# A change to a kernel

A Trainium2 kernel in raw Bass. Each change is traced through the code before it is run; then its result is given, and at the end why.

## The inputs

From the reference program:

~~~python
kernel_name = 'mk_vit_tower_postln_d1_tok_img768_r4_d856a1'
~~~

The reference program's inputs, by name, type and shape:

~~~text
x: float32 [16, 3, 96, 96]
L0_tok_pl_w: float32 [192, 3, 16, 16]
L0_tok_pl_b: float32 [192]
L0_tok_pl_dw: float32 [192, 1, 3, 3]
L0_tok_pl_pw: float32 [192, 192, 1, 1]
L0_tok_pl_pwb: float32 [192]
L0_tok_pg_w1: float32 [192, 768, 1, 1]
L0_tok_pg_b1: float32 [192]
L0_tok_pg_dw: float32 [192, 1, 3, 3]
L0_tok_pg_pw: float32 [192, 192, 1, 1]
L0_tok_pg_pwb: float32 [192]
L0_tok_pg_w2: float32 [192, 192, 1, 1]
L0_tok_pg_b2: float32 [192]
L0_tok_alpha: float32 [1, 192, 1, 1]
L0_tok_f1_dw: float32 [192, 1, 3, 3]
L0_tok_f1_pw: float32 [192, 192, 1, 1]
L0_tok_f1_pwb: float32 [192]
L0_tok_f2_dw: float32 [192, 1, 3, 3]
L0_tok_f2_pw: float32 [192, 192, 1, 1]
L0_tok_f2_pwb: float32 [192]
L0_tok_f3_dw: float32 [192, 1, 3, 3]
L0_tok_f3_pw: float32 [192, 192, 1, 1]
L0_tok_f3_pwb: float32 [192]
L0_tok_ln_g: float32 [192]
L0_tok_ln_b: float32 [192]
L0_tok_cls: float32 [1, 1, 192]
L0_attn_proj_w: float32 [192, 192]
L0_attn_proj_b: float32 [192]
L0_ffn_v_w: float32 [192]
L0_ffn_v_b: float32 []
L0_ffn_gate_w: float32 [192, 8]
L0_ffn_gate_b: float32 [8]
L0_ffn_w1: float32 [8, 192, 768]
L0_ffn_b1: float32 [8, 768]
L0_ffn_w2: float32 [8, 768, 192]
L0_ffn_b2: float32 [8, 192]
L0_ffn_out_w: float32 [2, 192]
L0_ffn_out_b: float32 [192]
L0_ffn_bk_scale: float32 [192]
~~~

## The kernel

This version passes the check below. Parts that the changes do not touch are left out, as marked.

~~~python
from contextlib import ExitStack
import numpy as np
import concourse.bass as bass
from concourse import mybir
F32 = mybir.dt.float32
F32R = mybir.dt.float32r
I32 = mybir.dt.int32
ALU = mybir.AluOpType
ACT = mybir.ActivationFunctionType
AX = mybir.AxisListType
P = 128
B, CIN, PATCH, G = 16, 3, 16, 6
NPX = G * G * B
HPX = NPX // 2
HB = B // 2
D = 192
DB = D - P
KP = CIN * PATCH * PATCH
KT = KP // P
TOK = NPX + B
NT = -(-TOK // P)
LAST = NPX - (NT - 1) * P
SEQ = G * G + 1
E, F = 8, 768
FK = F // P
EPS = 1e-5
K1 = NPX + 1
XW = 2 * P
S = (2 * K1 + E * (P - 1)) // P
NEAR = 2
SPEC = 64 + E + 1
CEN, LGT = D + 1, 2 * D + 1
TW = LGT + E + 1
PE_TAPS = [(-1, 0), (-1, -1), (-1, 1)]
PE_HELPS = [(0, 1), (1, 0), (1, 1), (2, 0), (2, 1)]
TAPS = [(0, 0)] + [(dy, dx) for dy in (-1, 0, 1) for dx in (-1, 0, 1) if (dy, dx) != (0, 0)]
V = {}
# ... lines 38 to 42 left out
NVEC = _n
R_TRI, R_ONE, R_THR, R_IOTA, R_VALID = 0, 2 * P, 3 * P, 3 * P + E * E * NT, 3 * P + E * E * NT + S * (E - 1)
R_HOME, R_SPARE = R_VALID + NT * E, R_VALID + NT * E + 2 * NT
R_COL, R_OFF = R_SPARE + S, R_SPARE + S + NEAR * P
R_POW = R_OFF + NT
NROUTE = R_POW + S
def tower(nc, x, vec, rows, had, w1t, plw, pw, projw, cls, ident, layout, route, w1, b1, w2, b2, outw, xd, yd, out):
    with ExitStack() as ctx:
        def sb(name, shape, dt=F32):
            return ctx.enter_context(nc.sbuf_tensor(name, shape, dt))
        def sem(name):
            return ctx.enter_context(nc.semaphore(name))
        ps = ctx.enter_context(nc.psum_tensor("ps", [P, 8, 512], F32))
# ... lines 56 to 77 left out
        diag_s = sb("diag_s", [P, 18 * P])
        diag = diag_s[:].rearrange("p (f t m k) -> p f t m k", f=3, t=2, m=3)
        zt = w1t_s[:].rearrange("p k c -> p (k c)")[:, 0:NT * D].rearrange("p (t d) -> p t d", t=NT)
        sent = sb("sent", [P, 2, NT, XW])
# ... lines 82 to 98 left out
        zero = sb("zero", [P, XW])
# ... lines 100 to 104 left out
        rk = sb("rk", [P, NT, E])
        sc = sb("sc", [P, 4, NT])
        comb = sb("comb", [P, NT, E])
        combp = sb("combp", [P, NT, SPEC])
        tri = sb("tri", [P, 3, P], F32R)
        pick = sb("pick", [P, NT, E])
# ... lines 111 to 113 left out
        slot = sb("slot", [P, NT, E])
        slot_sum = sb("slot_sum", [P, NT])
        slots = sb("slots", [P, 2, NT], I32)
        tile_cmp = sb("tile_cmp", [1, S, E - 1])
        tile_f = sb("tile_f", [1, S])
        tile_e = sb("tile_e", [1, 2], I32)
        word_f = sb("word_f", [1, 2])
        slot_f = sb("slot_f", [P, 2, NT])
        part = sb("part", [P, 2, NT, E])
        wslot = sb("wslot", [P, 2, NT])
        home_f = sb("home_f", [P, S])
        home = sb("home", [P, S], I32)
        warm = sb("warm", [P, 1])
        vt = sb("vt", [P, NT, P // HB])
        w1_s = sb("w1_s", [P, E, 2, F])
        w1_flat = w1_s[:].rearrange("p e t f -> p (e t f)")
        w2_s = sb("w2_s", [P, E, FK, D])
        w2_flat = w2_s[:].rearrange("p e k d -> p (e k d)")
        xg = arena[:, 0:S * XW].rearrange("p (i c) -> p i c", i=S)
        oh = arena[:, S * XW:S * XW + NEAR * NT * P].rearrange("p (i t s) -> p i t s", i=NEAR, t=NT)
        convf = conv[:].rearrange("p a t c -> p (a t c)")
        hT = convf[:, 0:2 * F].rearrange("p (r f) -> p r f", r=2)
        w1_cur = convf[:, 2 * F + 2 * XW:6 * F + 2 * XW].rearrange("p (r f) -> p r f", r=2)
        xs = convf[:, 2 * F:2 * F + 2 * XW].rearrange("p (r c) -> p r c", r=2)
        yg = diag_s[:, 0:NT * 2 * D].rearrange("p (t w d) -> p t w d", t=NT, w=2)
        vseq = sb("vseq", [64, SEQ])
        ar = sb("ar", [64, SEQ, 2])
        tr = sb("tr", [64, SEQ + 2, 2])
        sw = sb("sw", [64, 2, 2])
        phi = sb("phi", [B, SEQ, 2])
        zz = sb("zz", [B, 6, SEQ])
# ... lines 145 to 149 left out
        d_id = sem("ld_id")
        d_had, d_vec, d_plw, d_pw, d_misc, d_proj, d_ffn, d_cls, d_rows, d_route, d_w1, d_w2 = [
            sem("ld_" + n) for n in ("had", "vec", "plw", "pw", "misc", "proj", "ffn", "cls", "rows", "route", "w1", "w2")]
        d_x = [sem(f"ld_x{k}") for k in range(4)]
        d_clear = sem("slots_cleared")
        d_sent = sem("rows_sent")
        d_xg = [sem(f"ld_slots{k}") for k in range(5)]
        d_yd = sem("y_stored")
        d_yg = [sem(f"ld_y{t}") for t in range(NT)]
        d_out = sem("stored")
        diag_rdy = sem("diag_rdy")
        mid_tap = sem("mid_tap")
        tap_mm = sem("tap_mm")
# ... lines 163 to 172 left out
        v_done = sem("v_done")
# ... lines 174 to 196 left out
        home_rdy = sem("home_rdy")
# ... lines 198 to 204 left out
        slots_rdy = sem("slots_rdy")
        tile_e_rdy = sem("tile_e_rdy")
        comb_rdy = sem("comb_rdy")
# ... lines 208 to 219 left out
        y_rdy = sem("y_rdy")
# ... lines 221 to 225 left out
        def vcol(name, i=0, rows=slice(0, P)):
            return vecs[rows, V[name] + i:V[name] + i + 1]
        A, LO, HI = slice(0, P), slice(0, DB), slice(DB, P)
# ... lines 229 to 242 left out
        xg_ps = ps[:, 4, 0:XW]
        y_ps = (ps[:, 5, 0:D], ps[:, 6, 0:D])
        spec_ps = [ps[:, b, o:o + D] for b, o in ((7, 0), (7, D), (4, 0), (4, D), (0, 0))]
        pieces = ((NEAR, NEAR + 1), (NEAR + 1, NEAR + 2), (NEAR + 2, 8), (8, S))
        def load_y(queue, t):
            w = min(P, K1 - t * P)
            row = 1 + 2 * t * P
            queue.dma_start(yg[0:w, t, :, :],
                            yd[row:row + 2 * w, :].rearrange("(p c) d -> p c d", c=2)).then_inc(d_yg[t], 16)
        block = ctx.enter_context(nc.Block())
        @block.sync
        def _(sp):
            sp.dma_start(had_s[:], had).then_inc(d_had, 16)
            sp.dma_start(embed[:, :, 0:D], plw).then_inc(d_plw, 16)
            for g in range(2):
                for kh in range(2):
                    ks = slice(kh * KT // 2, (kh + 1) * KT // 2)
                    sp.dma_start(x_s[:, ks, g * HPX:(g + 1) * HPX], x[g, :, ks, :]).then_inc(d_x[2 * g + kh], 16)
            sp.dma_start(pw_s[:], pw).then_inc(d_pw, 16)
            sp.dma_start(layout_s[:], layout).then_inc(d_misc, 16)
            sp.dma_start(route_s[:], route).then_inc(d_route, 16)
            sp.wait_ge(w1_zero, 1)
            for e in range(E):
                sp.dma_start(w1_s[:, e, 0, :], w1[e, 0:P, :]).then_inc(d_w1, 16)
                sp.dma_start(w1_s[LO, e, 1, :], w1[e, P:D, :]).then_inc(d_w1, 16)
                sp.dma_start(w2_s[:, e, :, :], w2[e]).then_inc(d_w2, 16)
            sp.dma_start(w1_s[DB:DB + 1, :, 1, :], b1).then_inc(d_w1, 16)
            sp.wait_ge(zeroed, 1)
            sp.dma_start(xd.rearrange("(i p) c -> p i c", p=P),
                         zero[:].unsqueeze(1).to_broadcast([P, S, XW])).then_inc(d_clear, 16)
            sp.wait_ge(d_sent, 16 * 2 * NT)
            for k, (a, b) in enumerate(pieces):
                sp.dma_start(xg[:, a:b, :], xd[a * P:b * P, :].rearrange("(i p) c -> p i c", p=P)).then_inc(d_xg[k], 16)
            sp.dma_start(xg[:, 0:NEAR, D:XW],
                         xd[0:NEAR * P, D:XW].rearrange("(i p) c -> p i c", p=P)).then_inc(d_xg[len(pieces)], 16)
            sp.wait_ge(d_yd, 16 * S)
            for t in (0, 2, NT - 1):
                load_y(nc.sync, t)
            for t in (0, 2, NT - 1):
                sp.wait_ge(fin_rdy, t + 1)
                w = min(P, TOK - P * t)
                sp.dma_start(out[t * P:t * P + w, :], zt[0:w, t, :]).then_inc(d_out, 16)
            sp.wait_ge(d_out, 16 * NT)
        def spectral(pool):
            n = 4
            pool.wait_ge(vseq_rdy, 2)
            for i in range(SEQ):
                nc.gpsimd.tensor_tensor(sw[:, 0, :], tr[:, i, :], tr[:, i + 1, :], ALU.add).then_inc(p_done, 1)
                nc.gpsimd.tensor_tensor(sw[:, 1, :], ar[:, i, :], tr[:, i + 1, ::-1], ALU.mult).then_inc(p_done, 1)
                n += 2
                pool.wait_ge(p_done, n)
                nc.gpsimd.tensor_tensor(tr[:, i + 2, :], sw[:, 0, :], sw[:, 1, :], ALU.add).then_inc(p_done, 1)
                n += 1
                pool.wait_ge(p_done, n)
            def link(ins):
                nonlocal n
                ins.then_inc(p_done, 1)
                n += 1
                pool.wait_ge(p_done, n)
            link(nc.gpsimd.tensor_scalar(wi[:, 0:2], tr[0:B, SEQ + 1, :], 2.0 ** -60, None, ALU.mult))
            link(nc.gpsimd.tensor_tensor(wi[:, 2:4], wi[:, 0:2], wi[:, 0:2], ALU.mult))
            link(nc.gpsimd.tensor_tensor(wi[:, 4:5], wi[:, 2:3], wi[:, 3:4], ALU.add))
            link(nc.gpsimd.tensor_tensor(wi[:, 5:6], wi[:, 4:5], neghalf[0:B, NT:NT + 1], ALU.pow))
            link(nc.gpsimd.tensor_copy(phi[:], tr[32:32 + B, SEQ:0:-1, :]))
            th = tr[0:B, 1:SEQ + 1, :]
            link(nc.gpsimd.tensor_tensor(zz[:, 0, :], th[:, :, 0], phi[:, :, 0], ALU.mult))
            link(nc.gpsimd.tensor_tensor(zz[:, 1, :], th[:, :, 1], phi[:, :, 1], ALU.mult))
            link(nc.gpsimd.tensor_tensor(zz[:, 2, :], th[:, :, 0], phi[:, :, 1], ALU.mult))
            link(nc.gpsimd.tensor_tensor(zz[:, 3, :], th[:, :, 1], phi[:, :, 0], ALU.mult))
            link(nc.gpsimd.tensor_tensor(zz[:, 0, :], zz[:, 0, :], zz[:, 1, :], ALU.subtract))
            link(nc.gpsimd.tensor_tensor(zz[:, 1, :], zz[:, 2, :], zz[:, 3, :], ALU.add))
            link(nc.gpsimd.tensor_scalar(wi[:, 6:8], wi[:, 0:2], wi[:, 5:6], 2.0 ** -60, ALU.mult, ALU.mult))
            link(nc.gpsimd.tensor_scalar(zz[:, 2, :], zz[:, 0, :], wi[:, 6:7], None, ALU.mult))
            link(nc.gpsimd.tensor_scalar(zz[:, 3, :], zz[:, 1, :], wi[:, 7:8], None, ALU.mult))
            link(nc.gpsimd.tensor_scalar(zz[:, 4, :], zz[:, 1, :], wi[:, 6:7], None, ALU.mult))
            link(nc.gpsimd.tensor_scalar(zz[:, 5, :], zz[:, 0, :], wi[:, 7:8], None, ALU.mult))
            link(nc.gpsimd.tensor_tensor(ft[:, 0, :], zz[:, 5, :], zz[:, 4, :], ALU.subtract))
            link(nc.gpsimd.tensor_tensor(ft[:, 1, :], zz[:, 2, :], zz[:, 3, :], ALU.add))
            pool.wait_ge(combt_rdy, 1)
            link(nc.gpsimd.tensor_scalar(ft[:], ft[:], 10.0, -10.0, ALU.min, ALU.max))
            for f in range(2):
                r = slice(32 * f, 32 * f + B)
                mask = id_s[0:B, 0:B]
                for g in range(2):
                    nc.gpsimd.tensor_tensor(
                        gm[r, g * HPX:(g + 1) * HPX].rearrange("p (n b) -> p n b", b=HB),
                        ft[:, f, 1:SEQ].unsqueeze(2).to_broadcast([B, SEQ - 1, HB]),
                        mask[:, g * HB:(g + 1) * HB].unsqueeze(1).to_broadcast([B, SEQ - 1, HB]),
                        ALU.mult).then_inc(bk_rdy, 1)
                nc.gpsimd.tensor_tensor(gm[r, NPX:TOK], ft[:, f, 0:1].to_broadcast([B, B]), mask,
                                        ALU.mult).then_inc(bk_rdy, 1)
        @block.gpsimd
        def _(pool):
# ... lines 336 to 373 left out
            def inverse_root(k, grp):
                ts = (slice(0, 2), slice(2, NT))[grp]
                pool.wait_ge(var_rdy, k + 1)
                nc.gpsimd.tensor_tensor(rstd[:, ts], var[:, ts], neghalf[:, ts], ALU.pow).then_inc(rstd_rdy, 1)
# ... lines 378 to 390 left out
            pool.wait_ge(base_rdy, 3)
            nc.gpsimd.tensor_scalar(base[:], base[:], bsum[:, 0:1], None, ALU.subtract).then_inc(base_rdy, 1)
            pool.wait_ge(base_rdy, 4)
            nc.gpsimd.tensor_scalar(shared[:, :], shared[:, :], bsum[:, 1:2], None, ALU.subtract).then_inc(base_rdy, 1)
            pool.wait_ge(base_rdy, 5)
            for k, (c, ts, done) in enumerate(((0, slice(0, 2), 2), (1, slice(0, 2), 4), (0, slice(2, NT), 7),
                                               (1, slice(2, NT), 10))):
                if k:
                    pool.wait_ge(root_rdy, k)
                pool.wait_ge(sq_rdy, done)
                nc.gpsimd.tensor_tensor(root[:, c, ts], sq[:, c, ts], neghalf[:, ts], ALU.pow).then_inc(root_rdy, 1)
            pool.wait_ge(d_clear, 16)
            pool.wait_ge(padded, 11)
            pool.wait_ge(copied, 2 * NT)
            pool.wait_ge(slots_rdy, 2)
            for t in range(NT):
                w = min(P, K1 - t * P)
                for c in range(2):
                    nc.gpsimd.indirect_dma_start(
                        out=xd, out_offset=bass.IndirectOffsetOnAxis(ap=slots[0:w, c, t:t + 1], axis=0),
                        in_=sent[0:w, c, t, :], in_offset=None).then_inc(d_sent, 16)
            pool.wait_ge(d_sent, 16 * 2 * NT)
            spectral(pool)
            pool.wait_ge(home_rdy, 1)
            for i in range(S):
                pool.wait_ge(y_rdy, i + 1)
                nc.gpsimd.indirect_dma_start(
                    out=yd, out_offset=bass.IndirectOffsetOnAxis(ap=home[:, i:i + 1], axis=0),
                    in_=xg[:, i, 0:D], in_offset=None).then_inc(d_yd, 16)
            pool.wait_ge(d_yd, 16 * S)
            inverse_root(0, 0)
            inverse_root(1, 1)
        @block.scalar
        def _(act):
            act.dma_start(w1t_s[:], w1t).then_inc(d_had, 16)
# ... lines 426 to 428 left out
            act.dma_start(projb_s[:], projw[0:1, 2 * D:3 * D]).then_inc(d_proj, 16)
            act.dma_start(cls_s[LAST:LAST + B, :], cls.to_broadcast([B, D])).then_inc(d_cls, 16)
            act.dma_start(rowb[:], rows[0:1, 0:2 * D + E].to_broadcast([P, 2 * D + E])).then_inc(d_rows, 16)
            act.wait_ge(ow_zero, 2)
            bk_row = rows[0:1, 2 * D + E:3 * D + E]
            for f in range(2):
                act.dma_start(ow[32 * f:32 * f + B, :], outw[f:f + 1, :].to_broadcast([B, D])).then_inc(d_ffn, 16)
                act.dma_start(bkr[32 * f:32 * f + B, :], bk_row.to_broadcast([B, D])).then_inc(d_ffn, 16)
            act.dma_start(ow[64:64 + E, :], b2).then_inc(d_ffn, 16)
            act.dma_start(ow[SPEC - 1:SPEC, :], rows[0:1, 3 * D + E:4 * D + E]).then_inc(d_ffn, 16)
# ... lines 439 to 447 left out
            def px(g):
                return slice(g * HPX, (g + 1) * HPX)
            def embed_out(g):
                for t in range(3):
                    act.wait_ge(emb_mm, 3 * g + t + 1)
                    nc.scalar.activation(act_a[:, t, px(g)], ps[:, 4 * g + t, 0:HPX], ACT.Gelu,
                                         bias=vcol("bias1", t)).then_inc(gelu1, 1)
                    act.wait_ge(gelu1, 3 * g + t + 1)
                    middle_tap(g, t, A, V["dw1"])
            def middle_tap(g, t, rows_, taps):
                nc.scalar.activation(act_b[rows_, t, px(g)], act_a[rows_, t, px(g)], ACT.Identity,
                                     scale=vecs[rows_, taps + 9 * t + 4:taps + 9 * t + 5]).then_inc(mid_tap, 1)
            def evacuate(n, bank, dst, rows_, func, bias, scale=1.0):
                act.wait_ge(pw_mm, n)
                nc.scalar.activation(dst, ps[rows_, bank, 0:HPX], func, bias=bias, scale=scale).then_inc(pw_ev, 1)
            def branches(g):
                b, n = 4 * g, 6 * g
                evacuate(n + 1, b + 2, loc[:, 2, px(g)], A, ACT.Gelu, vcol("bias2", 2))
                evacuate(n + 2, b + 1, loc[HI, 1, px(g)], HI, ACT.Gelu, vcol("bias2", 1, HI))
                evacuate(n + 3, b, loc[:, 0, px(g)], A, ACT.Identity, vcol("bias2", 0))
                evacuate(n + 4, b + 1, loc[LO, 1, px(g)], LO, ACT.Identity, vcol("bias2", 1, LO))
                if g == 0:
                    act.wait_ge(gates, 1)
                evacuate(n + 5, b + 2, glob[:, 0, px(g)], A, ACT.Identity, gate[:, 6:7], gate[:, 2:3])
                evacuate(n + 6, b + 3, glob[LO, 1, px(g)], LO, ACT.Identity, gate[LO, 7:8], gate[LO, 3:4])
            def fusion(f, g):
                n, b = 12 + 4 * f + 2 * g, 4 * g
                fn = ACT.Relu if f < 2 else ACT.Identity
                evacuate(n + 1, b, act_a[:, 0, px(g)], A, fn, vcol("fb", 2 * f))
                evacuate(n + 2, b + 1, act_a[LO, 1, px(g)], LO, fn, vcol("fb", 2 * f + 1, LO))
                if f == 0:
                    act.wait_ge(pw_ev, n + 2)
                    for t, rows_ in ((0, A), (1, LO)):
                        middle_tap(g, t, rows_, V["dwf"] + 18)
# ... lines 482 to 506 left out
            def square(c, t, src, rows_):
                nc.scalar.activation(sq_out[rows_, c, t, :], src, ACT.Square, scale=scale,
                                     accum_out=sq[rows_, c, t:t + 1]).then_inc(sq_rdy, 1)
# ... lines 510 to 521 left out
            act.wait_ge(lg_max, 1)
            nc.scalar.activation(comb[:], lg[:], ACT.Exp).then_inc(lg_exp, 1)
            act.wait_ge(zeroed, 1)
            nc.scalar.activation(warm[:], zero[:, 0:1], ACT.Gelu_apprx_tanh)
            def take_rows(i):
                act.wait_ge(xg_mm, i + 1)
                if i >= 2:
                    act.wait_ge(p1_mm, i - 1)
                nc.scalar.copy(xs[:, i % 2, :], xg_ps).then_inc(xs_rdy, 1)
            def first_gelu(i):
                act.wait_ge(p1_mm, i + 1)
                if i >= 2:
                    act.wait_ge(p2_mm, i - 1)
                nc.scalar.activation(hT[:, i % 2, :], p1_ps[i % 2], ACT.Gelu_apprx_tanh).then_inc(hT_rdy, 1)
            take_rows(0)
            for i in range(S):
                if i + 1 == NEAR:
                    first_gelu(i)
                if i + 1 < S:
                    take_rows(i + 1)
                if i + 1 != NEAR:
                    first_gelu(i)
            act.wait_ge(d_yd, 16 * S)
            row = 1 + 2 * (K1 - 1)
            act.dma_start(yg[LAST + 1:LAST + B, NT - 1, :, :].rearrange("p c d -> p (c d)"),
                          yd[row:row + 2, :].rearrange("(o c) d -> o (c d)", o=1).to_broadcast([B - 1, 2 * D])
                          ).then_inc(d_yg[NT - 1], 16)
            for t in (1, 3):
                load_y(nc.scalar, t)
            for t in (1, 3):
                act.wait_ge(fin_rdy, t + 1)
                act.dma_start(out[t * P:(t + 1) * P, :], zt[:, t, :]).then_inc(d_out, 16)
        @block.vector
        def _(dve):
            n = 0
            def own(ins):
                nonlocal n
                n += 1
                ins.then_inc(v_done, 1)
                return n
            def link(ins):
                dve.wait_ge(v_done, own(ins))
            nc.vector.memset(zero[:], 0.0).then_inc(zeroed, 1)
            nc.vector.memset(ones[:], 1.0).then_inc(zeroed, 1)
            nc.vector.memset(unit[:], 0.0).then_inc(unit_rdy, 1)
# ... lines 567 to 577 left out
                def rect(buf, g, t, rows_, dy, dx, sy, sx):
                    y0, y1, x0, x1 = max(0, -dy), G - max(0, dy), max(0, -dx), G - max(0, dx)
                    v = buf[rows_, t, g * HPX:(g + 1) * HPX].rearrange("p (y x) -> p y x", y=G)
                    return v[:, y0 + sy:y1 + sy, (x0 + sx) * HB:(x1 + sx) * HB]
# ... lines 582 to 653 left out
            def norm_stats(src, tiles):
                for t, rows_ in tiles:
                    own(nc.vector.bn_stats(stats[rows_, t, :], src(t, rows_)))
                dve.wait_ge(v_done, n)
                for t, rows_ in tiles:
                    own(nc.vector.bn_aggr(mv[rows_, t, :], stats[rows_, t, :]))
                dve.wait_ge(v_done, n)
                ts = slice(tiles[0][0], tiles[-1][0] + 1)
                nc.vector.tensor_scalar(var[:, ts], mv[:, ts, 1], EPS, None, ALU.add).then_inc(var_rdy, 1)
# ... lines 663 to 671 left out
            def per_token(c):
                return root[:, c, :].unsqueeze(2).to_broadcast([P, NT, E + 1])
# ... lines 674 to 683 left out
            nc.vector.tensor_tensor(vt[:], lgv[:, :, E:E + 1].to_broadcast([P, NT, P // HB]),
                                    blk_s.unsqueeze(1).to_broadcast([P, NT, P // HB]), ALU.mult).then_inc(vt_rdy, 1)
            dve.wait_ge(v_done, n)
            cand = lg[:].unsqueeze(2).to_broadcast([P, NT, E, E])
            for e in range(E):
# ... lines 689 to 694 left out
            own(nc.vector.tensor_reduce(sc[:, 0, :], lg[:], AX.X, ALU.max))
            dve.wait_ge(v_done, n)
            link(nc.vector.tensor_reduce(rk[:], lgt[:], AX.X, ALU.add))
            dve.wait_ge(d_route, 16)
            nc.vector.scalar_tensor_tensor(out=pickr[:], in0=rk[:], scalar=1.5,
                                           in1=route_s[:, R_VALID:R_VALID + NT * E].rearrange("p (t e) -> p t e", t=NT),
                                           op0=ALU.is_lt, op1=ALU.mult).then_inc(pick_rdy, 1)
            own(nc.vector.tensor_scalar(pick[:], rk[:], 1.5, None, ALU.is_lt))
            nc.vector.tensor_tensor(lg[:], lg[:], sc[:, 0, :].unsqueeze(2).to_broadcast([P, NT, E]),
                                    ALU.subtract).then_inc(lg_max, 1)
            dve.wait_ge(lg_exp, 1)
            link(nc.vector.tensor_tensor(comb[:], pick[:], comb[:], ALU.mult))
            link(nc.vector.tensor_reduce(sc[:, 1, :], comb[:], AX.X, ALU.add))
            link(nc.vector.reciprocal(sc[:, 2, :], sc[:, 1, :]))
            link(nc.vector.tensor_tensor(comb[:], comb[:], sc[:, 2, :].unsqueeze(2).to_broadcast([P, NT, E]), ALU.mult))
            dve.wait_ge(padded, 11)
            nc.vector.tensor_copy(combp[:, :, 64:64 + E], comb[:]).then_inc(comb_rdy, 1)
            dve.wait_ge(rank_mm, 1)
            link(nc.vector.tensor_tensor(
# ... lines 714 to 719 left out
            link(nc.vector.tensor_tensor(slot[:], slot[:], pick[:], ALU.mult))
            nc.vector.tensor_reduce(slots[:, 0, :], slot[:], AX.X, ALU.max).then_inc(slots_rdy, 1)
            link(nc.vector.tensor_reduce(slot_sum[:], slot[:], AX.X, ALU.add))
            dve.wait_ge(slots_rdy, 1)
            nc.vector.tensor_tensor(slots[:, 1, :], slot_sum[:], slots[:, 0, :], ALU.subtract).then_inc(slots_rdy, 1)
            dve.wait_ge(slots_rdy, 2)
            link(nc.vector.tensor_tensor(slot_f[:], slots[:], route_s[:, R_OFF:R_OFF + NT].unsqueeze(1).to_broadcast(
                [P, 2, NT]), ALU.add))
# ... lines 728 to 741 left out
            def stage_w1(i):
                expert = words[i // (S // 2)] >> (3 * (i % (S // 2))) & (E - 1)
                if i >= 2:
                    dve.wait_ge(p1_mm, i - 1)
                nc.vector.tensor_copy(w1_cur[:, i % 2, :],
                                      w1_flat[:, bass.ds(expert * (2 * F), 2 * F)]).then_inc(w1_cur_rdy, 1)
            stage_w1(0)
            for i in range(1, NEAR):
                for t in range(NT):
                    own(nc.vector.tensor_scalar(oh[:, i, t, :], column[i], slot_f[:, 1, t:t + 1], None, ALU.is_equal))
                dve.wait_ge(v_done, n)
                for t in range(NT):
                    nc.vector.scalar_tensor_tensor(out=oh[:, i, t, :], in0=column[i], scalar=slot_f[:, 0, t:t + 1],
                                                   in1=oh[:, i, t, :], op0=ALU.is_equal,
                                                   op1=ALU.add).then_inc(near_rdy, 1)
                stage_w1(i)
            dve.wait_ge(slots_rdy, 2)
            for c in range(2):
                link(nc.vector.tensor_tensor(part[:, c, :, :], slot[:],
                                             slots[:, c, :].unsqueeze(2).to_broadcast([P, NT, E]), ALU.is_equal))
                link(nc.vector.tensor_tensor(part[:, c, :, :], part[:, c, :, :], comb[:], ALU.mult))
                own(nc.vector.tensor_reduce(wslot[:, c, :], part[:, c, :, :], AX.X, ALU.add))
            dve.wait_ge(d_ffn, 16 * 7)
            nc.vector.tensor_tensor(ow[:], ow[:], bkr[:], ALU.mult).then_inc(ow_rdy, 1)
            dve.wait_ge(v_mm, 1)
            for r, order in ((slice(0, 32), slice(None)), (slice(32, 64), slice(None, None, -1))):
                own(nc.vector.tensor_scalar(vseq[r, order], v_ps[r, :], vcol("v_b", 0, r), 3.0, ALU.add, ALU.min))
            dve.wait_ge(v_done, n)
            link(nc.vector.tensor_scalar(vseq[:], vseq[:], -3.0, -2.0, ALU.max, ALU.add))
            nc.vector.tensor_copy(ar[:, :, 1], vseq[:]).then_inc(vseq_rdy, 1)
            nc.vector.tensor_scalar(ar[:, :, 0], vseq[:], -1.0, None, ALU.mult).then_inc(vseq_rdy, 1)
            dve.wait_ge(combt_mm, 1)
            nc.vector.tensor_copy(gm[:], combt_ps[:, 0:TOK]).then_inc(combt_rdy, 1)
            link(nc.vector.memset(zt[HI, NT - 1, :], 0.0))
            for i in range(S):
                if i == NEAR:
                    for k in range(len(pieces) + 1):
                        dve.wait_ge(d_xg[k], 16)
                    link(nc.vector.scalar_tensor_tensor(
                        out=home_f[:], in0=xg[:, :, D + 1], scalar=0.0, in1=route_s[:, R_SPARE:R_SPARE + S],
                        op0=ALU.is_equal, op1=ALU.mult))
                    nc.vector.tensor_tensor(home[:], home_f[:], xg[:, :, D + 1], ALU.add).then_inc(home_rdy, 1)
                if i + 2 < S:
                    stage_w1(i + 2)
                dve.wait_ge(p2_mm, i + 1)
                nc.vector.tensor_copy(xg[:, i, 0:D], y_ps[i % 2]).then_inc(y_rdy, 1)
            def zt_src(t, r):
                return zt[r, t, :]
            q = NT - 1
            token_rows = full[:q] + [(q, slice(0, TOK - q * P))]
            def combine(tiles):
                for t, r in tiles:
                    dve.wait_ge(d_yg[t], 16 if t < q else 32)
                    for c in range(2):
                        dve.wait_ge(v_done, n)
                        own(nc.vector.scalar_tensor_tensor(out=zt[r, t, :], in0=yg[r, t, c, :],
                                                           scalar=wslot[r, c, t:t + 1], in1=zt[r, t, :],
                                                           op0=ALU.mult, op1=ALU.add))
                dve.wait_ge(v_done, n)
            def last_norm(tiles, k):
                dve.wait_ge(rstd_rdy, k)
                for t, r in tiles:
                    nc.vector.tensor_scalar(zt[r, t, :], zt[r, t, :], mv[r, t, 0:1], rstd[r, t:t + 1],
                                            ALU.subtract, ALU.mult).then_inc(fin_rdy, 1)
            dve.wait_ge(spec_mm, 1)
            dve.wait_ge(copied, NT)
# ... lines 808 to 816 left out
        def _(pe):
# ... lines 818 to 826 left out
            def embed_half(g):
                for m in range(3):
                    for k in range(KT):
                        if m == 0:
                            pe.wait_ge(d_x[2 * g + k // (KT // 2)], 16)
                        if m == 1 and k == 0 and g == 0:
                            pe.wait_ge(had_cp, 4)
                        last = mm(ps[:, 4 * g + m, 0:HPX], embed[:, k, m * P:(m + 1) * P],
                                  x_s[:, k, g * HPX:(g + 1) * HPX], start=(k == 0), stop=(k == KT - 1))
                    last.then_inc(emb_mm, 1)
            def pointwise(conv_, src, g, bank, ka_tile, m, orows):
                c = slice(g * HPX, (g + 1) * HPX)
                mm(ps[orows, bank, 0:HPX], pw_s[:, conv_, 0, m], src[:, ka_tile, c], start=True, stop=False)
                mm(ps[orows, bank, 0:HPX], pw_s[:, conv_, 1, m], src[:, 1, c],
                   start=False, stop=True).then_inc(pw_mm, 1)
            MA, MB = slice(0, P), slice(P, D)
            def branches(g):
                b = 4 * g
                pe.wait_ge(dw_done, 3 * g + 3)
                pointwise(1, act_b, g, b + 2, 2, MA, A)
                pointwise(1, act_b, g, b + 1, 2, MB, HI)
                pointwise(0, act_b, g, b, 0, MA, A)
                pointwise(0, act_b, g, b + 1, 0, MB, LO)
                pe.wait_ge(pw_ev, 6 * g + 4)
                pointwise(2, loc, g, b + 2, 2, MA, A)
                pointwise(2, loc, g, b + 3, 2, MB, LO)
            def fusion(f, g):
                b = 4 * g
                src = act_b
                pe.wait_ge(dw_done, 6 + 4 * f + 2 * g + 2)
                pointwise(3 + f, src, g, b, 0, MA, A)
                pointwise(3 + f, src, g, b + 1, 0, MB, LO)
            def taps(f, g):
                if f == 0:
                    pe.wait_ge(mixed, 2 * g + 2)
                elif f == 1:
                    pe.wait_ge(pw_ev, 12 + 2 * g + 2)
                else:
                    pe.wait_ge(mixed, 4 + 2 * g + 2)
                pe.wait_ge(diag_rdy, 6 * (f + 1))
                for t, rows_ in ((0, A), (1, LO)):
                    tap_sums((act_a, act_a, glob)[f], g, t, rows_, diag[:, f, t], 4 * g + 2 + t)
            def tap_sums(src, g, t, rows_, mats, bank):
                v = src[rows_, t, g * HPX:(g + 1) * HPX].rearrange("p (y x) -> p y x", y=G)
                o = ps[rows_, bank, 0:HPX].rearrange("p (y x) -> p y x", y=G)
                for m, (dy, dx) in enumerate(PE_TAPS):
                    x0, x1 = max(0, -dx), G - max(0, dx)
                    last = mm(o[:, 1:G, x0 * HB:x1 * HB], mats[rows_, m, 0:rows_.stop],
                              v[:, 0:G - 1, (x0 + dx) * HB:(x1 + dx) * HB],
                              start=(m == 0), stop=(m == len(PE_TAPS) - 1))
                last.then_inc(tap_mm, 1)
# ... lines 878 to 917 left out
            def token_rows(tiles, part):
                for t in tiles:
                    c = slice(t * P, min((t + 1) * P, NPX))
                    o, done = (cen_ps[t], cen_mm) if part.start == 0 else (tok_ps[t], tok_mm)
                    mm(o[tok_rows[t]], act_b[:, 0, c], wt[:, 0, part], start=True, stop=False)
                    mm(o[tok_rows[t]], act_b[:, 1, c], wt[:, 1, part], start=False, stop=True).then_inc(done, 1)
# ... lines 924 to 948 left out
            def pick_rows(i):
                pe.wait_ge(near_rdy, (i + 1) * NT)
                if i:
                    pe.wait_ge(xs_rdy, i)
                for c in range(2):
                    for t in range(NT):
                        last = mm(xg_ps[:, c * P:(c + 1) * P], ht[:, t, c * P:(c + 1) * P], oh[:, i, t, :],
                                  start=(t == 0), stop=(t == NT - 1))
                last.then_inc(xg_mm, 1)
            pe.wait_ge(padded, 11)
            pe.wait_ge(copied, NT)
            pick_rows(0)
            pe.wait_ge(comb_rdy, 1)
            for t in range(NT):
                last = nc.tensor.transpose(combt_ps[:, t * P:(t + 1) * P], combp[:, t, :], id_s[:])
            last.then_inc(combt_mm, 1)
            pe.wait_ge(tile_e_rdy, 1)
            words = [nc.tensor.value_load(tile_e[0:1, k:k + 1], min_val=0, max_val=E ** (S // 2) - 1) for k in range(2)]
            pe.wait_ge(d_w2, 16 * E)
            def turn_rows(i):
                for k, (a, b) in enumerate(pieces):
                    if a == i:
                        pe.wait_ge(d_xg[k], 16)
                if i:
                    pe.wait_ge(xs_rdy, i)
                nc.tensor.transpose(xg_ps[:, 0:P], xg[:, i, 0:P], id_s[:])
                nc.tensor.transpose(xg_ps[:, P:], xg[:, i, P:], id_s[:]).then_inc(xg_mm, 1)
            def first_product(i):
                pe.wait_ge(xs_rdy, i + 1)
                pe.wait_ge(w1_cur_rdy, i + 1)
                if i >= 2:
                    pe.wait_ge(hT_rdy, i - 1)
                for c in range(FK):
                    for k in range(2):
                        last = mm(p1_ps[i % 2][:, c * P:(c + 1) * P],
                                  w1_cur[:, i % 2, k * F + c * P:k * F + (c + 1) * P],
                                  xs[:, i % 2, k * P:(k + 1) * P], start=(k == 0), stop=(k == 1))
                last.then_inc(p1_mm, 1)
            def second_product(i):
                expert = words[i // (S // 2)] >> (3 * (i % (S // 2))) & (E - 1)
                if i == 0:
                    pe.wait_ge(combt_rdy, 1)
                pe.wait_ge(hT_rdy, i + 1)
                if i >= 2:
                    pe.wait_ge(y_rdy, i - 1)
                for k in range(FK):
                    last = mm(y_ps[i % 2], hT[:, i % 2, k * P:(k + 1) * P],
                              w2_flat[:, bass.ds(expert * (FK * D) + k * D, D)], start=(k == 0), stop=(k == FK - 1))
                last.then_inc(p2_mm, 1)
# ... lines 998 to 1018 left out
def haar_matrix():
    k = np.arange(256)[:, None]
    px = np.arange(256)[None, :]
    r, c = px // 16, px % 16
    s = np.zeros((256, 256), np.int64)
    for lv in range(4):
        band = (k >> (2 * (3 - lv))) & 3
        s += (band >> 1) * ((c >> lv) & 1) + (band & 1) * ((r >> lv) & 1)
    return np.where(s % 2, -0.0625, 0.0625).astype(np.float32)
def kernel(**inputs):
# ... lines 1029 to 1033 left out
    def parts(v):
        v = v.reshape(D, -1)
        o = np.zeros((P, 2, v.shape[1]), f32)
        o[:, 0] = v[:P]
        o[:DB, 1] = v[P:]
        return o
    def three(a, g):
        a, g = a.reshape(D, -1), g.reshape(D, -1)
        return np.stack([a[:P], np.concatenate([a[P:], g[P:]]), g[:P]], 1)
    vec = np.zeros((P, NVEC), f32)
    def put(name, v):
        v = v.reshape(P, -1)
        vec[:, V[name]:V[name] + v.shape[1]] = v
# ... lines 1047 to 1080 left out
    route = np.zeros((P, NROUTE), f32)
# ... lines 1082 to 1084 left out
    a, e, k = np.ogrid[0:E, 0:E, 0:NT]
    route[:, R_THR:R_IOTA] = np.where(e < a, P * k, 1 << 20).reshape(1, -1)
    route[:, R_IOTA:R_VALID] = np.repeat(np.arange(S), E - 1)
    valid = np.arange(NT * P).reshape(NT, P).T < K1
    route[:, R_VALID:R_HOME] = np.repeat(valid, E, 1)
    token = np.arange(NT * P).reshape(NT, P).T
    route[:, R_HOME:R_SPARE] = np.concatenate([1 + 2 * token, 2 + 2 * token], 1)
    route[:, R_SPARE:R_COL] = 1 + 2 * K1 + np.arange(S * P).reshape(S, P).T
    route[:, R_COL:R_OFF] = np.arange(NEAR * P)
    route[:, R_OFF:R_POW] = np.where(token < K1, 0, 1 << 20)
    route[:, R_POW:] = E ** (np.arange(S) % (S // 2))
    arrays = {
        "x": x, "vec": vec, "rows": rows, "had": had, "w1t": w1t, "plw": plw, "pw": pw, "projw": projw,
        "cls": t["cls"].reshape(1, D), "ident": ident, "layout": layout, "route": route,
# ... lines 1099 to 1101 left out
    nc = bacc.Bacc("TRN2", target_bir_lowering=False, num_devices=1)
    arrays = {k: np.ascontiguousarray(v) for k, v in arrays.items()}
    args = {k: nc.dram_tensor("in_" + k, v.shape, mybir.dt.from_np(v.dtype), kind="ExternalInput").ap()
            for k, v in arrays.items()}
    out = nc.dram_tensor("out_tokens", (TOK, D), F32, kind="ExternalOutput").ap()
    xd = nc.dram_tensor("slot_rows", (S * P, XW), F32, kind="Internal").ap()
    yd = nc.dram_tensor("slot_results", (1 + 2 * K1 + S * P, D), F32, kind="Internal").ap()
    tower(nc, xd=xd, yd=yd, out=out, **args)
    r = run_bass_kernel_spmd(nc, [{"in_" + k: v for k, v in arrays.items()}], core_ids=[0])
    got = np.asarray(r.results[0]["out_tokens"])
    px = got[:NPX].reshape(2, G * G, HB, D).transpose(0, 2, 1, 3).reshape(B, G * G, D)
    return np.concatenate([got[NPX:][:, None], px], axis=1)
~~~

## The check

Each version is built for the chip and then run in the instruction-level simulator with its race detector on. The run must end, and the outputs must be finite and agree with the reference within bounds. A version can fail by a data race, a semaphore race, a deadlock, NaN or inf, wrong values, a read of memory that it has not written, or a refusal by the build. The simulator fills memory that was never written with NaN and refuses most reads of bytes that still belong to an earlier tile. The race detector takes semaphore waits and drains, with what follows from them, as order. Queue order serves between TensorE's matmuls and transposes, except in the row-tile case below; on another engine it does not order a compute instruction's write after an earlier compute instruction's read, whatever the distance. It also counts as data races, when nothing orders them, two engines on one PSUM bank and 32-partition quadrant, reads included; two matmuls from different row tiles of one tiling mode into one bank and quadrant; and two Pool instructions in which different Q7 cores both read or both write the same 16 partitions, the cores being counted from each operand's start partition. A wait on an engine's compute instruction covers its earlier compute instructions. Most reads of SBUF or PSUM bytes last written under another tensor's name are refused, padding included.

## Change 1, to the kernel above

~~~diff
--- before.py
+++ after.py
@@ -28,6 +28,8 @@
 XW = 2 * P
 S = (2 * K1 + E * (P - 1)) // P
 NEAR = 2
+EARLY = 7
+YROWS = -(-(1 + K1 + S * P) // P) * P
 SPEC = 64 + E + 1
 CEN, LGT = D + 1, 2 * D + 1
 TW = LGT + E + 1
@@ -119,8 +121,7 @@
         tile_e = sb("tile_e", [1, 2], I32)
         word_f = sb("word_f", [1, 2])
         slot_f = sb("slot_f", [P, 2, NT])
-        part = sb("part", [P, 2, NT, E])
-        wslot = sb("wslot", [P, 2, NT])
+        above = sb("above", [P, 3, NT, 2 * E])
         home_f = sb("home_f", [P, S])
         home = sb("home", [P, S], I32)
         warm = sb("warm", [P, 1])
@@ -135,7 +136,9 @@
         hT = convf[:, 0:2 * F].rearrange("p (r f) -> p r f", r=2)
         w1_cur = convf[:, 2 * F + 2 * XW:6 * F + 2 * XW].rearrange("p (r f) -> p r f", r=2)
         xs = convf[:, 2 * F:2 * F + 2 * XW].rearrange("p (r c) -> p r c", r=2)
-        yg = diag_s[:, 0:NT * 2 * D].rearrange("p (t w d) -> p t w d", t=NT, w=2)
+        yg = diag_s[:, 0:NT * D].rearrange("p (t d) -> p t d", t=NT)
+        share = [diag_s[:, NT * D + k * NT * E:NT * D + (k + 1) * NT * E].rearrange("p (t e) -> p t e", t=NT)
+                 for k in range(2)]
         vseq = sb("vseq", [64, SEQ])
         ar = sb("ar", [64, SEQ, 2])
         tr = sb("tr", [64, SEQ + 2, 2])
@@ -153,6 +156,9 @@
         d_x = [sem(f"ld_x{k}") for k in range(4)]
         d_clear = sem("slots_cleared")
         d_sent = sem("rows_sent")
+        d_near = sem("ld_near")
+        picked = sem("picked")
+        shares = sem("shares")
         d_xg = [sem(f"ld_slots{k}") for k in range(5)]
         d_yd = sem("y_stored")
         d_yg = [sem(f"ld_y{t}") for t in range(NT)]
@@ -246,9 +252,7 @@
         pieces = ((NEAR, NEAR + 1), (NEAR + 1, NEAR + 2), (NEAR + 2, 8), (8, S))
         def load_y(queue, t):
             w = min(P, K1 - t * P)
-            row = 1 + 2 * t * P
-            queue.dma_start(yg[0:w, t, :, :],
-                            yd[row:row + 2 * w, :].rearrange("(p c) d -> p c d", c=2)).then_inc(d_yg[t], 16)
+            queue.dma_start(yg[0:w, t, :], yd[1 + t * P:1 + t * P + w, :]).then_inc(d_yg[t], 16)
         block = ctx.enter_context(nc.Block())
         @block.sync
         def _(sp):
@@ -270,11 +274,13 @@
             sp.wait_ge(zeroed, 1)
             sp.dma_start(xd.rearrange("(i p) c -> p i c", p=P),
                          zero[:].unsqueeze(1).to_broadcast([P, S, XW])).then_inc(d_clear, 16)
+            sp.dma_start(yd.rearrange("(i p) d -> p i d", p=P),
+                         zero[:, 0:D].unsqueeze(1).to_broadcast([P, YROWS // P, D])).then_inc(d_clear, 16)
             sp.wait_ge(d_sent, 16 * 2 * NT)
+            sp.dma_start(xg[:, 0:NEAR, D:XW],
+                         xd[0:NEAR * P, D:XW].rearrange("(i p) c -> p i c", p=P)).then_inc(d_near, 16)
             for k, (a, b) in enumerate(pieces):
                 sp.dma_start(xg[:, a:b, :], xd[a * P:b * P, :].rearrange("(i p) c -> p i c", p=P)).then_inc(d_xg[k], 16)
-            sp.dma_start(xg[:, 0:NEAR, D:XW],
-                         xd[0:NEAR * P, D:XW].rearrange("(i p) c -> p i c", p=P)).then_inc(d_xg[len(pieces)], 16)
             sp.wait_ge(d_yd, 16 * S)
             for t in (0, 2, NT - 1):
                 load_y(nc.sync, t)
@@ -283,10 +289,45 @@
                 w = min(P, TOK - P * t)
                 sp.dma_start(out[t * P:t * P + w, :], zt[0:w, t, :]).then_inc(d_out, 16)
             sp.wait_ge(d_out, 16 * NT)
+        def add_result(pool, i):
+            pool.wait_ge(y_rdy, i + 1)
+            if i:
+                pool.wait_ge(d_yd, 16 * i)
+            else:
+                pool.wait_ge(home_rdy, 1)
+            nc.gpsimd.indirect_dma_start(
+                out=yd, out_offset=bass.IndirectOffsetOnAxis(ap=home[:, i:i + 1], axis=0),
+                in_=xg[:, i, 0:D], in_offset=None, compute_op=ALU.add).then_inc(d_yd, 16)
+        def choice_weights(pool):
+            n = 0
+            def link(ins):
+                nonlocal n
+                ins.then_inc(shares, 1)
+                n += 1
+                pool.wait_ge(shares, n)
+            def fold(buf, out):
+                link(nc.gpsimd.tensor_tensor(buf[:, :, 0:4], buf[:, :, 0:4], buf[:, :, 4:8], ALU.add))
+                link(nc.gpsimd.tensor_tensor(buf[:, :, 0:2], buf[:, :, 0:2], buf[:, :, 2:4], ALU.add))
+                link(nc.gpsimd.tensor_tensor(out, buf[:, :, 0:1], buf[:, :, 1:2], ALU.add))
+            link(nc.gpsimd.memset(above[:], 0.0))
+            pool.wait_ge(picked, 1)
+            link(nc.gpsimd.tensor_copy(above[:, 0, :, 0:E], pick[:]))
+            link(nc.gpsimd.tensor_tensor(above[:, 1, :, 0:E], above[:, 0, :, 1:E + 1], above[:, 0, :, 2:E + 2], ALU.add))
+            link(nc.gpsimd.tensor_tensor(above[:, 2, :, 0:E], above[:, 1, :, 0:E], above[:, 1, :, 2:E + 2], ALU.add))
+            link(nc.gpsimd.tensor_tensor(above[:, 0, :, 0:E], above[:, 2, :, 0:E], above[:, 2, :, 4:E + 4], ALU.add))
+            pool.wait_ge(comb_rdy, 1)
+            link(nc.gpsimd.tensor_tensor(share[1], above[:, 0, :, 0:E], comb[:], ALU.mult))
+            link(nc.gpsimd.tensor_tensor(share[0], comb[:], share[1], ALU.subtract))
+            for c in range(2):
+                fold(share[c], sent[:, c, :, D + 2:D + 3])
         def spectral(pool):
             n = 4
             pool.wait_ge(vseq_rdy, 2)
+            done = 0
             for i in range(SEQ):
+                if i % 5 == 4 and done < EARLY:
+                    add_result(pool, done)
+                    done += 1
                 nc.gpsimd.tensor_tensor(sw[:, 0, :], tr[:, i, :], tr[:, i + 1, :], ALU.add).then_inc(p_done, 1)
                 nc.gpsimd.tensor_tensor(sw[:, 1, :], ar[:, i, :], tr[:, i + 1, ::-1], ALU.mult).then_inc(p_done, 1)
                 n += 2
@@ -399,24 +440,21 @@
                     pool.wait_ge(root_rdy, k)
                 pool.wait_ge(sq_rdy, done)
                 nc.gpsimd.tensor_tensor(root[:, c, ts], sq[:, c, ts], neghalf[:, ts], ALU.pow).then_inc(root_rdy, 1)
-            pool.wait_ge(d_clear, 16)
+            pool.wait_ge(d_clear, 32)
             pool.wait_ge(padded, 11)
             pool.wait_ge(copied, 2 * NT)
-            pool.wait_ge(slots_rdy, 2)
-            for t in range(NT):
-                w = min(P, K1 - t * P)
-                for c in range(2):
+            choice_weights(pool)
+            for c in range(2):
+                pool.wait_ge(slots_rdy, c + 1)
+                for t in range(NT):
+                    w = min(P, K1 - t * P)
                     nc.gpsimd.indirect_dma_start(
                         out=xd, out_offset=bass.IndirectOffsetOnAxis(ap=slots[0:w, c, t:t + 1], axis=0),
                         in_=sent[0:w, c, t, :], in_offset=None).then_inc(d_sent, 16)
             pool.wait_ge(d_sent, 16 * 2 * NT)
             spectral(pool)
-            pool.wait_ge(home_rdy, 1)
-            for i in range(S):
-                pool.wait_ge(y_rdy, i + 1)
-                nc.gpsimd.indirect_dma_start(
-                    out=yd, out_offset=bass.IndirectOffsetOnAxis(ap=home[:, i:i + 1], axis=0),
-                    in_=xg[:, i, 0:D], in_offset=None).then_inc(d_yd, 16)
+            for i in range(EARLY, S):
+                add_result(pool, i)
             pool.wait_ge(d_yd, 16 * S)
             inverse_root(0, 0)
             inverse_root(1, 1)
@@ -542,9 +580,7 @@
                 if i + 1 != NEAR:
                     first_gelu(i)
             act.wait_ge(d_yd, 16 * S)
-            row = 1 + 2 * (K1 - 1)
-            act.dma_start(yg[LAST + 1:LAST + B, NT - 1, :, :].rearrange("p c d -> p (c d)"),
-                          yd[row:row + 2, :].rearrange("(o c) d -> o (c d)", o=1).to_broadcast([B - 1, 2 * D])
+            act.dma_start(yg[LAST + 1:LAST + B, NT - 1, :], yd[K1:K1 + 1, :].to_broadcast([B - 1, D])
                           ).then_inc(d_yg[NT - 1], 16)
             for t in (1, 3):
                 load_y(nc.scalar, t)
@@ -699,7 +735,7 @@
             nc.vector.scalar_tensor_tensor(out=pickr[:], in0=rk[:], scalar=1.5,
                                            in1=route_s[:, R_VALID:R_VALID + NT * E].rearrange("p (t e) -> p t e", t=NT),
                                            op0=ALU.is_lt, op1=ALU.mult).then_inc(pick_rdy, 1)
-            own(nc.vector.tensor_scalar(pick[:], rk[:], 1.5, None, ALU.is_lt))
+            nc.vector.tensor_scalar(pick[:], rk[:], 1.5, None, ALU.is_lt).then_inc(picked, 1)
             nc.vector.tensor_tensor(lg[:], lg[:], sc[:, 0, :].unsqueeze(2).to_broadcast([P, NT, E]),
                                     ALU.subtract).then_inc(lg_max, 1)
             dve.wait_ge(lg_exp, 1)
@@ -755,12 +791,6 @@
                                                    in1=oh[:, i, t, :], op0=ALU.is_equal,
                                                    op1=ALU.add).then_inc(near_rdy, 1)
                 stage_w1(i)
-            dve.wait_ge(slots_rdy, 2)
-            for c in range(2):
-                link(nc.vector.tensor_tensor(part[:, c, :, :], slot[:],
-                                             slots[:, c, :].unsqueeze(2).to_broadcast([P, NT, E]), ALU.is_equal))
-                link(nc.vector.tensor_tensor(part[:, c, :, :], part[:, c, :, :], comb[:], ALU.mult))
-                own(nc.vector.tensor_reduce(wslot[:, c, :], part[:, c, :, :], AX.X, ALU.add))
             dve.wait_ge(d_ffn, 16 * 7)
             nc.vector.tensor_tensor(ow[:], ow[:], bkr[:], ALU.mult).then_inc(ow_rdy, 1)
             dve.wait_ge(v_mm, 1)
@@ -775,7 +805,7 @@
             link(nc.vector.memset(zt[HI, NT - 1, :], 0.0))
             for i in range(S):
                 if i == NEAR:
-                    for k in range(len(pieces) + 1):
+                    for k in range(len(pieces)):
                         dve.wait_ge(d_xg[k], 16)
                     link(nc.vector.scalar_tensor_tensor(
                         out=home_f[:], in0=xg[:, :, D + 1], scalar=0.0, in1=route_s[:, R_SPARE:R_SPARE + S],
@@ -783,20 +813,20 @@
                     nc.vector.tensor_tensor(home[:], home_f[:], xg[:, :, D + 1], ALU.add).then_inc(home_rdy, 1)
                 if i + 2 < S:
                     stage_w1(i + 2)
+                if i == 0:
+                    dve.wait_ge(d_near, 16)
                 dve.wait_ge(p2_mm, i + 1)
-                nc.vector.tensor_copy(xg[:, i, 0:D], y_ps[i % 2]).then_inc(y_rdy, 1)
+                nc.vector.tensor_scalar(xg[:, i, 0:D], y_ps[i % 2], xg[:, i, D + 2:D + 3], None,
+                                        ALU.mult).then_inc(y_rdy, 1)
             def zt_src(t, r):
                 return zt[r, t, :]
             q = NT - 1
             token_rows = full[:q] + [(q, slice(0, TOK - q * P))]
             def combine(tiles):
+                dve.wait_ge(v_done, n)
                 for t, r in tiles:
                     dve.wait_ge(d_yg[t], 16 if t < q else 32)
-                    for c in range(2):
-                        dve.wait_ge(v_done, n)
-                        own(nc.vector.scalar_tensor_tensor(out=zt[r, t, :], in0=yg[r, t, c, :],
-                                                           scalar=wslot[r, c, t:t + 1], in1=zt[r, t, :],
-                                                           op0=ALU.mult, op1=ALU.add))
+                    own(nc.vector.tensor_tensor(zt[r, t, :], yg[r, t, :], zt[r, t, :], ALU.add))
                 dve.wait_ge(v_done, n)
             def last_norm(tiles, k):
                 dve.wait_ge(rstd_rdy, k)
@@ -1088,8 +1118,8 @@
     valid = np.arange(NT * P).reshape(NT, P).T < K1
     route[:, R_VALID:R_HOME] = np.repeat(valid, E, 1)
     token = np.arange(NT * P).reshape(NT, P).T
-    route[:, R_HOME:R_SPARE] = np.concatenate([1 + 2 * token, 2 + 2 * token], 1)
-    route[:, R_SPARE:R_COL] = 1 + 2 * K1 + np.arange(S * P).reshape(S, P).T
+    route[:, R_HOME:R_SPARE] = np.concatenate([1 + token, 1 + token], 1)
+    route[:, R_SPARE:R_COL] = 1 + K1 + np.arange(S * P).reshape(S, P).T
     route[:, R_COL:R_OFF] = np.arange(NEAR * P)
     route[:, R_OFF:R_POW] = np.where(token < K1, 0, 1 << 20)
     route[:, R_POW:] = E ** (np.arange(S) % (S // 2))
@@ -1105,7 +1135,7 @@
             for k, v in arrays.items()}
     out = nc.dram_tensor("out_tokens", (TOK, D), F32, kind="ExternalOutput").ap()
     xd = nc.dram_tensor("slot_rows", (S * P, XW), F32, kind="Internal").ap()
-    yd = nc.dram_tensor("slot_results", (1 + 2 * K1 + S * P, D), F32, kind="Internal").ap()
+    yd = nc.dram_tensor("slot_results", (YROWS, D), F32, kind="Internal").ap()
     tower(nc, xd=xd, yd=yd, out=out, **args)
     r = run_bass_kernel_spmd(nc, [{"in_" + k: v for k, v in arrays.items()}], core_ids=[0])
     got = np.asarray(r.results[0]["out_tokens"])
~~~

### Trace

1. Diff in order.
 - Constants: `EARLY = 7`, `YROWS`.
 - `part` and `wslot` go; `above` [P,3,NT,16] arrives.
 - `yg` halves; `share[0..1]` are cut from `diag_s` behind it.
 - New semaphores are `d_near`, `picked` and `shares`.
 - `load_y` reads one row per token.
 - Sync: a second clear for `yd` on `d_clear`; the near load of `xg[:, 0:2, D:XW]` moves ahead onto `d_near`.
 - Pool: `add_result` (accumulating scatter), `choice_weights` (writes `sent[:, c, :, D + 2:D + 3]`), adds inside `spectral`, `d_clear` 32, scatter loop by choice.
 - Scalar: one-row class broadcast.
 - Vector: `pick` increments `picked`; the weight block is removed; y is multiplied by `xg[:, i, D + 2:D + 3]`; `combine` is a plain add.
 - Host: home rows become 1+token, spare rows 1+K1+slot, and `yd` has YROWS rows.

2. Sizes. NPX=576, K1=577, TOK=592, NT=5, LAST=64, S=2170//128=16. The highest spare row is 1+577+2047=2625. YROWS = 21*128 = 2688, so row 2625 fits, and the clear view of 21 row blocks is exact. `zero[:, 0:D]` has 192 columns. Bounds hold.

3. Does a repeated index in an accumulating scatter lose an addend? The Trainium skill's DMA page says that duplicate destinations within one DMA keep only one addend. Tile i serves one expert, in which a token has at most one slot; empty slots have column D+1 equal to 0 and take distinct spare rows. The two choices of a token therefore sit in different DMAs. `pool.wait_ge(d_yd, 16 * i)` makes each wait for the full count of its predecessors. For i=0 it is `home_rdy`; for i=1 count 16; for i=15 count 240. The initial zeros come through `pool.wait_ge(d_clear, 32)`, a full count for both clears. Closed by those waits.

4. Deadlock in `spectral`? Adds happen at i=4,9,14,19,24,29,34, seven in all, and EARLY..15 follow. add_result(0) needs `home_rdy`, issued by Vector at its trip i=2, after y 0 and 1. Vector gets there with `vseq_rdy` already issued by itself, `combt_mm` from PE, `d_xg` after `d_sent`, which Pool has waited for before `spectral`. `second_product` waits on `combt_rdy`, `hT_rdy` and `y_rdy`, none from Pool. No cycle appears in the printed lines.

5. Near load. Vector at i=0 waits for `d_near` 16 before reading `xg[:, 0, D + 2]`; i=1 inherits it. At i=2 the four `d_xg` waits precede `home_f` and the scalar reads of tiles 2..15. The y write covers columns 0:192 and the scalar is column 194, so they do not overlap. A PSUM input with an SBUF scalar is legal for Vector. Closed.

6. `pick` lost its `own`. The later `comb` multiply waits for `lg_exp`, which follows `lg_max`, a Vector increment issued after `pick`; a wait on that instruction covers earlier ones. `n` falls by one consistently. Pool waits for `picked` 1. The `comb` read follows `comb_rdy`, whose Vector instruction comes after the linked final `comb`. Nothing printed writes either again.

7. Arithmetic of `choice_weights`. above1[e]=p[e+1]+p[e+2]; above2[e]=p[e+1..e+4]; above0[e]=p[e+1..e+8], with zeros from index 8 up thanks to the memset. The lower picked expert gets 1 and the higher gets 0. share[1] is the lower one's weight, share[0] the higher one's. slots[:,0] is the maximum slot, so the higher expert; slots[:,1] the lower. They match. In `fold`, 8 goes to 4, 2, 1; output [P,5,1] agrees. Each step is linked by `shares`.

8. `share` storage: floats 960..1040 of `diag_s` (2304). The old readers are PE tap matmuls; `comb_rdy` follows logits computed from PE results issued later than the taps, so those reads are over. `yg` is 0..960, loaded after `d_yd` 256. Distinct, same tensor name.

9. Output side. The tile 4 load covers partitions 0..64 (w=65); the class broadcast covers 65..79 from row 577 = 1+576, the class token's row. `d_yg[4]` reaches 32. `combine` reads 80 rows. Sums are already weighted. Good.

10. The new column in `sent`: who else reads it? Pool's scatters come after the linked fold on the same engine. The transposed rows put column 194 in `xs`, against w1 rows past the bias; those rows are under `w1_zero`, whose memset is left out, and the home column already travels the same way. The weight is finite, so zero rows give zero.

11. PE's `pick_rows` reads `ht[:, t, c * P:(c + 1) * P]` for c=0,1, so all 256 columns, 194 included. What is `ht`? Its definition is left out. The printed evidence: its width is XW, its partition axis is tokens, and PE guards it with `pe.wait_ge(padded, 11)` and `pe.wait_ge(copied, NT)`. Pool guards both halves of `sent` with `padded` 11 and `copied` 2*NT. Ten copies fill 2*5 tiles of `sent`; a separate `ht` filled by the first five would leave only five for ten tiles of `sent`, unless a copy covered both halves. The counts fit `ht` being `sent[:, 0]`, the first five copies filling choice 0.

12. Under that reading, is Pool's write of `sent[:, 0, t, 194]` ordered with PE's read? Pool writes it after `comb_rdy` 1 and the fold of share[0]. PE's pick_rows(0) needs `near_rdy` 5 and pick_rows(1) needs `near_rdy` 10 and `xs_rdy` 1. `near_rdy` comes from Vector, which waits on `rank_mm` and `slots_rdy` but never on `shares` or `d_sent` there. Nor does Pool wait on `xg_mm` before writing. PE's first wait tied to `d_sent` is `d_xg[0]` in turn_rows(2), after both near picks. Neither order is established. Before the change, Pool and the DMAs only read `sent` at this stage, so this access is new.

13. Could the weight column make values wrong? Either value seen by PE lands in `xs` rows against zero w1 rows, and the real column of tiles 0 and 1 is reloaded from `xd`. The hazard would be order only, not numbers.

14. Ranking. Accumulation, deadlock, bounds and arithmetic close on printed lines. The remaining fault is the Pool write to column D+2 against the PE read through `ht`, unordered on every schedule if `ht` is the first half of `sent`, which the copy counts suggest but no printed line states. The forecast is a data race, with a pass if `ht` is a separate buffer.

Verdict before the run: it fails with a data race (chance of passing: 36 in 100).

### Result

The version failed with a data race.

~~~text
RaceCondition: Single-core race (core 0)
READ(sent) without proper synchronization with prior op WRITE(sent) which is Pool instruction #61, but this READ is only synchronized with Pool instructions through #51.
Prior Instruction I-209 :  PL TensorTensor wait:S[shares]>=9 out=[dt.float32@sent_set+194:[[2560, 128], [256, 5]]] in=[dt.float32@diag_s_set+960:[[2304, 128], [8, 5]], dt.float32@diag_s_set+961:[[2304, 128], [8, 5]]] op=AluOpType.add  update:S[shares]++1
Current Instruction I-1771 :  PE Matmult out=[dt.float32@ps_set+2176:[[4096, 128], [1, 128]]] in=[dt.float32@arena_set+4096:[[5760, 128], [1, 128]], dt.float32@sent_set+128:[[2560, 128], [1, 128]]] start_tensor_calc=True stop_tensor_calc=False tile_size=(128, 128) tile_position=(0, 0) 
~~~

## Trying a fix

Step 12 found it. Pool #61, I-209, waits for `shares` 9 and writes `sent_set+194`; PE I-1771 reads `sent_set+128`, 128 columns, synchronized only through Pool #51. A repair must order the pair; Pool waiting for both near picks also keeps the new column out of them.

~~~diff
--- before.py
+++ after.py
@@ -319,4 +319,5 @@
             link(nc.gpsimd.tensor_tensor(share[1], above[:, 0, :, 0:E], comb[:], ALU.mult))
             link(nc.gpsimd.tensor_tensor(share[0], comb[:], share[1], ALU.subtract))
+            pool.wait_ge(xg_mm, NEAR)
             for c in range(2):
                 fold(share[c], sent[:, c, :, D + 2:D + 3])
~~~

`xg_mm` 2 follows both near picks, so each of their reads of choice 0 precedes the weight write. The later increments follow on PE. The picks need `near_rdy` 10 and `xs_rdy` 1, neither from the scatters on printed lines. The new risk is a cycle if the left-out PE loop places something fed by `d_sent` before pick 1, which is unlikely. A second fault in the accumulating stores may have been hidden. Chance of passing: 80 in 100.

The patched version failed with a data race.

~~~text
RaceCondition: Serialization hazard (Pool instruction with Q7 core 2 reading SBUF partitions 32-47 then Pool instruction with Q7 core 0 reading SBUF partitions 32-47): the earlier instruction completes at semaphore $127 >= 112 and engine Pool has only waited for $127 >= 96 when the current instruction issues; two Q7 cores both reading, or both writing, the same 16 SBUF partitions at the same time can corrupt data and hang the Pool engine (seen on trn2 hardware). Make the Pool engine wait for the earlier instruction's completion before it issues the current one.
Earlier instruction:
[cut]
~~~

### A second try, on top of the first

The first fault is gone: the run no longer reports `sent`, but one that it hid. The message is cut before its instructions, so the match rests on its counts: 112 is 16 * 7, and 96 is 16 * 6. The seventh early `add_result` raises `d_yd` to 112, having waited for 96. It reads `home[:, i:i + 1]` on all partitions, so core 2 reads 32-47. The `phi` copy then reads `tr[32:32 + B, SEQ:0:-1, :]`; counted from start partition 32, core 0 reads 32-47. Its `p_done` wait says nothing of `d_yd`. Moving adds into `spectral` set it off. A wait for 16 * EARLY before the copy closes it; the recurrence and other printed reads start at partition 0.

~~~diff
--- before.py
+++ after.py
@@ -346,4 +346,5 @@
             link(nc.gpsimd.tensor_tensor(wi[:, 4:5], wi[:, 2:3], wi[:, 3:4], ALU.add))
             link(nc.gpsimd.tensor_tensor(wi[:, 5:6], wi[:, 4:5], neghalf[0:B, NT:NT + 1], ALU.pow))
+            pool.wait_ge(d_yd, 16 * EARLY)
             link(nc.gpsimd.tensor_copy(phi[:], tr[32:32 + B, SEQ:0:-1, :]))
             th = tr[0:B, 1:SEQ + 1, :]
~~~

The wait covers all seven early adds before core 0 reads 32-47. All seven are issued by trip 34, so 112 is reachable and no cycle arises; later increments come after the wait. The `gm` stores at partition 32 write, while the following adds read, so that pair is not of the reported kind. A further hidden fault could still appear in the weighted sums or the final loads. Chance of passing: 85 in 100.

The patched version passed the check.

The run confirms both waits together. The first alone failed, the second alone was not run, and the patched version was not run on a chip. The waits cure both faults by real order. The first gives up overlap: both folds, and so every row scatter, start after the two near picks, although the picks read choice 0 alone. Its freedom from a cycle rested on a guess at the left-out PE loop. The second holds the `phi` copy for the seventh add. The run that passed reports no further fault.

## Why change 1 failed

For the first fault the deciding rule comes from the check: semaphore waits or drains, with what follows from them, order two engines. The Trainium skill's overview likewise calls unsynced concurrent access to the same memory a real hazard. Before the change no printed line wrote `sent` after the copies, and PE's wait for `copied` protected the picks.

For the second, the check counts as a race two Pool instructions in which different Q7 cores both read the same 16 partitions, the cores being counted from each operand's start partition. Before the change the stores into `yd` followed `spectral`, and `pool.wait_ge(d_sent, 16 * 2 * NT)` closed the scatters before it, so no indirect DMA was open at the `phi` copy.

On a chip the stale column would likely meet zero `w1` rows, but the lines filling those rows and the old column are left out, so harm from the first fault is unclear (not run). The hazard of two cores on the same 16 partitions is real on trn2.

The trace in hindsight. Steps 11 and 12 decided the first fault. S = 16, YROWS = 2688, spare row 2625, the seven early adds at 4 to 34, and 65 plus 15 rows in tile 4 all recount. Step 11 rested on a guess about the left-out definition of `ht`, drawn from the `copied` counts; the first message settles it by naming `sent_set+128`. The zero `w1` rows in steps 10 and 13 also rest on left-out lines, and the messages leave them unproved. Steps 3 and 4 checked the early adds for lost addends and deadlock, not for Q7 cores, so the trace did not reach the second fault: the add at trip 34 stays open at the `phi` copy. Step 14 is therefore false where it calls the write to column D+2 the remaining fault: the overlap of two Q7 cores remained as well.

To carry over. When a change adds a late write to a spare column of a staged buffer, list every engine that reads whole rows of it, aliases included, and find the waits or drains that order each read with the new write. When it moves DMAs into a run of Pool instructions, count the cores from each operand's start partition, and check that each DMA has completed before an instruction in which a different Q7 core reads the 16 partitions that a Q7 core reads for the DMA, or writes those that a Q7 core writes for it.
